# A change to a kernel

A Trainium2 kernel in raw Bass. Each change is traced through the code before it is run; then its result is given, and at the end why.

## The inputs

From the reference program:

~~~python
kernel_name = 'mk_gnn_resnorm_d2_gnn_r32_7a5b5e'
~~~

The reference program's inputs, by name, type and shape:

~~~text
x: float32 [625, 256]
src: int32 [20625]
dst: int32 [20625]
edge_attr_256: float32 [20625, 256]
edge_attr_64: float32 [20625, 64]
L0_gnn_We1: float32 [256, 512]
L0_gnn_be1: float32 [512]
L0_gnn_We2: float32 [512, 256]
L0_gnn_be2: float32 [256]
L0_gnn_Wn1: float32 [256, 512]
L0_gnn_bn1: float32 [512]
L0_gnn_Wn2: float32 [512, 256]
L0_gnn_bn2: float32 [256]
L0_gnn_eps: float32 [1]
L1_gnn_W1: float32 [320, 256]
L1_gnn_b1: float32 [256]
L1_gnn_W2: float32 [256, 256]
L1_gnn_b2: float32 [256]
L1_gnn_Wg: float32 [320, 256]
L1_gnn_bg: float32 [256]
L1_gnn_gamma: float32 [256]
L1_gnn_beta: float32 [256]
~~~

## The kernel

This version passes the check below. Parts that the changes do not touch are left out, as marked.

~~~python
from contextlib import ExitStack
import concourse.bass as bass
from concourse import mybir
F32 = mybir.dt.float32
F32R = mybir.dt.float32r
BF16 = mybir.dt.bfloat16
I32 = mybir.dt.int32
U32 = mybir.dt.uint32
ALU = mybir.AluOpType
ACT = mybir.ActivationFunctionType
AX = mybir.AxisListType
P = 128
NODES = 625
NT = 5
NP = NODES // NT
NHALF = (320, 305)
EDGES = 20625
BLK = 512
TPB = BLK // P
NBLK = -(-EDGES // BLK)
TILES = NBLK * TPB
FULL_TILES = EDGES // P
TAIL = EDGES - FULL_TILES * P
D = 256
KD = D // P
HID = 512
KH = HID // P
DE = 64
WIN = 64
NWIN = -(-NODES // WIN)
ACC = NODES + WIN - 1
LN_EPS = 1e-5
PAD_DST = -100000
LAG = 5
PAIRS = (NBLK - LAG) // 2
assert LAG + 2 * PAIRS == NBLK and 2 * DE == P
def run_steps(eng, step, last, first=0, pairs=PAIRS):
    for b in range(first, LAG):
        step(b, b // 2, b % 2)
    with eng.Fori(0, pairs) as i:
        step(2 * i + LAG, i + LAG // 2, LAG % 2)
        step(2 * i + LAG + 1, i + (LAG + 1) // 2, (LAG + 1) % 2)
    for b in range(LAG + 2 * pairs, last + 1):
        step(b, b // 2, b % 2)
def at_least(b, k):
    return b >= k if isinstance(b, int) else True
def inside(b):
    return 0 <= b < NBLK if isinstance(b, int) else True
def gnn_two_layers(nc, x, xT, src, dst, dst_first, efT, eaT, We1, be1, We2, be2, Wn1, bn1, Wn2, bn2, eps,
                   W1, b1, W2, b2, Wg, bg, gamma, beta, out):
    with ExitStack() as ctx:
        def sb(name, shape, dt=F32):
            return ctx.enter_context(nc.sbuf_tensor(name, shape, dt))
        def sem(name):
            return ctx.enter_context(nc.semaphore(name))
        def two(name):
            return [sem(name + "0"), sem(name + "1")]
        xtab = nc.dram_tensor("xtab", [NODES, D], F32, kind="Internal").ap()
        ptab = nc.dram_tensor("ptab", [NODES, 2 * D], F32, kind="Internal").ap()
# ... lines 60 to 63 left out
        we1 = [sb(f"we1_{n}", [P, KD, HID], F32R) for n in "hl"]
        we2 = [sb(f"we2_{n}", [P, KH, D], F32R) for n in "hl"]
        w2 = [sb(f"w2_{n}", [P, KD, D], F32R) for n in "hl"]
        wp_hi = sb("wp_hi", [P, 2 * D], F32R)
        wp = sb("wp", [P, 2 * D], F32R)
# ... lines 69 to 75 left out
        be1c = sb("be1c", [P, KH])
# ... lines 77 to 96 left out
        src_all = sb("src_all", [P, TILES], I32)
        src_slot = sb("src_slot", [P, 2, TPB], I32)
        turn = sb("turn", [1, 1])
        dst_i = sb("dst_i", [P, TILES], I32)
        dst_f = sb("dst_f", [P, TILES])
        dst_r = sb("dst_r", [P, TILES])
# ... lines 103 to 107 left out
        iota = sb("iota", [P, NWIN * WIN])
        raw = sb("raw", [P, 2, KD, BLK])
        xh = sb("xh", [P, 2, KD, BLK], F32R)
        xl = sb("xl", [P, 2, KD, BLK], F32R)
        hh = sb("hh", [P, 2, KH, BLK], F32R)
        hl = sb("hl", [P, 2, KH, BLK], F32R)
        hf = sb("hf", [P, 2, BLK])
        xg = sb("xg", [P, 2, TPB, 2 * D])
        mf_gate = sb("mf_gate", [P, 2, 2, TPB, D])
        mf = mf_gate[:, 0, :, :, :]
        gate = mf_gate[:, 1, :, :, :]
        mp = [sb(f"mp_{n}", [P, 2, TPB, D], BF16) for n in range(3)]
        r1T = xg[:, :, :, :].rearrange("p a t d -> p (a t d)")[:, 0:KH * NODES].rearrange("p (k n) -> p k n", k=KH)
        pt = mf_gate[0:NP, :, :, :, :].rearrange("p g a t d -> p (g a t d)")[:, 0:NT * 2 * D].rearrange("p (t d) -> p t d", t=NT)
        onehot = sb("onehot", [P, 2, TPB, WIN], BF16)
        bank = [ctx.enter_context(nc.psum_tensor(f"bank{i}", [P, 512], F32)) for i in range(8)]
# ... lines 124 to 129 left out
        L = [{n: sem(f"{n}_l{k}") for n in
# ... lines 131 to 133 left out
        loaded = [two("loaded_l0_"), two("loaded_l1_")]
        gathered = [two("gathered_l0_"), two("gathered_l1_")]
# ... lines 136 to 139 left out
        xt_mm, xt_done, p_mm, p_done, fin_mm, fin_done, res_done = (sem(n) for n in (
            "xt_mm", "xt_done", "p_mm", "p_done", "fin_mm", "fin_done", "res_done"))
        block = ctx.enter_context(nc.Block())
        def rows(w, n):
            return w.rearrange("(k p) n -> p k n", p=P)
        @block.sync
        def _(sp):
            def load0(b, half, q):
                if at_least(b, 2):
                    sp.wait_ge(L[0]["lo_done"], b - 1)
                sp.dma_start(raw[:, q, :, :], efT[:, :, bass.ds(b * BLK, BLK)]).then_inc(loaded[0][q], 16)
            def load1(b, half, q):
                if at_least(b, 2):
                    sp.wait_ge(L[1]["lo_done"], b - 1)
                else:
                    sp.wait_ge(L[0]["lo_done"], NBLK)
                sp.dma_start(raw[0:DE, q, 0, :], eaT[:, bass.ds(b * BLK, BLK)]).then_inc(loaded[1][q], 16)
                sp.dma_start(raw[DE:P, q, 0, :], eaT[:, bass.ds(b * BLK, BLK)]).then_inc(loaded[1][q], 16)
            load0(0, 0, 0)
            sp.dma_start(we1_raw[:, :, :], rows(We1, HID)).then_inc(s_we1, 16)
            sp.dma_start(we2_raw[:, :, :], rows(We2, D)).then_inc(s_we2, 16)
# ... lines 161 to 192 left out
        def _(pool):
# ... lines 194 to 201 left out
            nc.gpsimd.affine_select(out=ident[:, :], in_=ident[:, :], compare_op=ALU.not_equal, fill=1.0, base=0,
                                    pattern=[[-1, P]], channel_multiplier=1).then_inc(pool_const, 1)
            def slots(k, b, q):
                nc.gpsimd.tensor_copy(src_slot[:, q, :], src_all[:, bass.ds(b * TPB, TPB)]).then_inc(L[k]["slot_done"], 1)
            def gather(k, b, half, q, table, width):
                if at_least(b, 2):
                    pool.wait_ge(L[k]["m_done" if k == 0 else "gate_in"], 2 * (b - 1))
                    if k == 1:
                        pool.wait_ge(L[1]["h_mm"], KD * (b - 1))
                pool.wait_ge(L[k]["slot_done"], b + 1)
                nc.gpsimd.tensor_tensor(turn[:, :], iota[0:1, 0:1], iota[0:1, 0:1], ALU.subtract)
                for t in range(TPB):
                    nc.gpsimd.indirect_dma_start(
                        xg[:, q, t, 0:width], None, table,
                        bass.IndirectOffsetOnAxis(ap=src_slot[:, q, t:t + 1].bitcast(U32), axis=0),
                    ).then_inc(gathered[k][q], 16)
                if at_least(b, 1):
                    pool.wait_ge(gathered[k][1 - q], 64 * (half + (q == 1)))
                if not isinstance(b, int) or b + 1 < NBLK:
                    slots(k, b + 1, 1 - q)
                else:
                    slots(k, 0, 1 - q)
            def lo(k, b, q, n):
                pool.wait_ge(L[k]["hi_done"], b + 1)
                if at_least(b, 2):
                    pool.wait_ge(L[k]["h_mm" if k == 0 else "u_mm"], (b - 1) * (KH if k == 0 else 2))
                elif k == 1:
                    pool.wait_ge(L[0]["h_mm"], NBLK * KH)
                nc.gpsimd.tensor_tensor(xl[:, q, 0:n, :], raw[:, q, 0:n, :], xh[:, q, 0:n, :].bitcast(F32),
                                        ALU.subtract).then_inc(L[k]["lo_done"], 1)
            def step0(b, half, q):
                gather(0, b, half, q, xtab, D)
                if not isinstance(b, int) or b + 2 < NBLK:
                    lo(0, b + 2, q, KD)
# ... lines 236 to 239 left out
            pool.wait_ge(s_xtab, 16)
            run_steps(pool, step0, NBLK - 1, pairs=PAIRS - 1)
            def part2_last(b, q):
                pool.wait_ge(L[1]["mp1_done"], 2 * b + 2)
                nc.gpsimd.tensor_tensor(mp[2][:, q, TPB - 1, :], mf[:, q, TPB - 1, :], mp[1][:, q, TPB - 1, :],
                                        ALU.subtract).then_inc(L[1]["mp2_pool"], 1)
            def step1(b, half, q):
                if not isinstance(b, int) or b + 1 < NBLK:
                    gather(1, b + 1, half + (q == 1), 1 - q, ptab, 2 * D)
                if inside(b - 2):
                    part2_last(b - 2, q)
                if not isinstance(b, int) or b + 1 < NBLK:
                    lo(1, b + 1, 1 - q, 1)
            pool.wait_ge(gathered[0][0], 64 * ((NBLK + 1) // 2))
            pool.wait_ge(L[0]["slot_done"], NBLK + 1)
            slots(1, 0, 0)
            lo(1, 0, 0, 1)
            pool.wait_ge(L[0]["m_done"], 2 * NBLK)
            pool.wait_ge(s_ptab, 16)
            gather(1, 0, 0, 0, ptab, 2 * D)
            run_steps(pool, step1, NBLK + 1, pairs=PAIRS - 1)
        @block.scalar
        def _(act):
            def hi(k, b, half, q, n):
                act.wait_ge(loaded[k][q], (16 if k == 0 else 32) * (half + 1))
                if at_least(b, 2):
                    act.wait_ge(L[k]["h_mm" if k == 0 else "u_mm"], (b - 1) * (KH if k == 0 else 2))
                    act.wait_ge(L[k]["lo_done"], b - 1)
                elif k == 1:
                    act.wait_ge(L[0]["h_mm"], NBLK * KH)
                nc.scalar.activation(xh[:, q, 0:n, :], raw[:, q, 0:n, :], ACT.Copy).then_inc(L[k]["hi_done"], 1)
            hi(0, 0, 0, 0, KD)
            act.wait_ge(s_we1, 16)
            nc.scalar.activation(we1[0][:, :, :], we1_raw[:, :, :], ACT.Copy).then_inc(hi_w, 1)
# ... lines 274 to 278 left out
            hi(0, 1, 0, 1, KD)
            act.wait_ge(s_small, 48)
            def h_chunk(b, q, m):
                n = TPB * b + m
                act.wait_ge(L[0]["h_mm"], n + 1)
                if at_least(b, 2):
                    act.wait_ge(L[0]["z_mm"], 2 * (b - 1))
                nc.scalar.activation(hh[:, q, m, :], bank[m][:, :], ACT.Relu, bias=be1c[:, m:m + 1])
                if m >= 2 or at_least(b, 1):
                    act.wait_ge(L[0]["hl_done"], n - 1)
                nc.scalar.activation(hf[:, m % 2, :], bank[m][:, :], ACT.Relu, bias=be1c[:, m:m + 1]).then_inc(L[0]["h_evac"], 1)
            def part0(k, b, q, c):
                tiles = slice(2 * c, 2 * c + 2)
                act.wait_ge(L[k]["m_done"], 2 * b + c + 1)
                if at_least(b, 2):
                    act.wait_ge(L[k]["summed"], b - 1)
                elif k == 1:
                    act.wait_ge(L[0]["summed"], NBLK)
                nc.scalar.activation(mp[0][:, q, tiles, :], mf[:, q, tiles, :],
                                     ACT.Relu if k == 0 else ACT.Copy).then_inc(L[k]["mp0_done"], 1)
            def part1(k, b, q, c):
                tiles = slice(2 * c, 2 * c + 2)
                act.wait_ge(L[k]["rest_done"], 2 * b + c + 1)
                nc.scalar.activation(mp[1][:, q, tiles, :], mf[:, q, tiles, :], ACT.Copy).then_inc(L[k]["mp1_done"], 1)
            def step0(b, half, q):
                if inside(b - 2):
                    part0(0, b - 2, q, 1)
                if inside(b):
                    h_chunk(b, q, 0)
                if inside(b - 2):
                    part1(0, b - 2, q, 1)
                if inside(b):
                    for m in range(1, KH):
                        h_chunk(b, q, m)
                if inside(b - 1):
                    part0(0, b - 1, 1 - q, 0)
                if not isinstance(b, int) or b + 2 < NBLK:
                    hi(0, b + 2, half + 1, q, KD)
                if inside(b - 1):
                    part1(0, b - 1, 1 - q, 0)
# ... lines 319 to 330 left out
            def roots(k):
                act.wait_ge(ln, k)
                nc.scalar.activation(sd[:, :], mv[:, :, 1], ACT.Sqrt).then_inc(sq, 1)
            roots(1)
            def gates(b, q):
                act.wait_ge(L[1]["gate_in"], 2 * (b + 1))
                nc.scalar.activation(gate[:, q, :, :], gate[:, q, :, :], ACT.Sigmoid).then_inc(L[1]["gate_done"], 1)
            def rh(b, q, k):
                act.wait_ge(L[1]["h_mm"], KD * b + k + 1)
                if at_least(b, 2):
                    act.wait_ge(L[1]["z_mm"], 2 * (b - 1))
                nc.scalar.activation(hh[:, q, k, :], bank[k][:, :], ACT.Relu).then_inc(L[1]["rh_done"], 1)
            def step1(b, half, q):
                if inside(b):
                    rh(b, q, 0)
                if inside(b - 2):
                    part1(1, b - 2, q, 1)
                if inside(b):
                    rh(b, q, 1)
                if inside(b - 1):
                    gates(b - 1, 1 - q)
                if not isinstance(b, int) or b + 1 < NBLK:
                    hi(1, b + 1, half + (q == 1), 1 - q, 1)
                if inside(b - 1):
                    part0(1, b - 1, 1 - q, 0)
                    part0(1, b - 1, 1 - q, 1)
                    part1(1, b - 1, 1 - q, 0)
            run_steps(act, step1, NBLK + 1, pairs=PAIRS - 1)
            roots(2)
            roots(3)
        @block.tensor
        def _(pe):
            pe.wait_ge(prep, 2)
            nc.tensor.matmul(bank[6][:, 0:NBLK], ones1[0:1, :], first_f[0:1, :], start=True, stop=True).then_inc(base_ps, 1)
            def scatter(k, b, q, gen):
                S = L[k]
                pe.wait_ge(S["mp2_done"], 2 * b + 2)
                if k == 1:
                    pe.wait_ge(S["mp2_pool"], b + 1)
                for w in range(NWIN if gen else 1):
                    n = NWIN * b + w if gen else b
                    u = w % 2 if gen else q
                    pe.wait_ge(S["oh_done"], n + 1)
                    if at_least(b, 2) or w >= 2 or (gen and at_least(b, 1)):
                        pe.wait_ge(S["acc_done"], n - 1)
                    for f in range(KD):
                        for t in range(TPB):
                            for part, m in enumerate(mp):
                                mm = nc.tensor.matmul(bank[6 + u][:, f * WIN:(f + 1) * WIN], m[:, q, t, f * P:(f + 1) * P],
                                                      onehot[:, u, t, :], start=(t == 0 and part == 0),
                                                      stop=(t == TPB - 1 and part == len(mp) - 1))
                    mm.then_inc(S["summed" if w == (NWIN - 1 if gen else 0) else "window_mm"], 1)
            def h_mm(b, q):
                pe.wait_ge(L[0]["hi_done"], b + 1)
                pe.wait_ge(L[0]["lo_done"], b + 1)
                for m in range(KH):
                    if at_least(b, 1):
                        pe.wait_ge(L[0]["h_evac"], TPB * (b - 1) + m + 1)
                    passes = [(k, w, v) for k in range(KD) for w, v in ((0, xh), (0, xl), (1, xh))]
                    for n, (k, w, v) in enumerate(passes):
                        mm = nc.tensor.matmul(bank[m][:, :], we1[w][:, k, m * P:(m + 1) * P], v[:, q, k, :],
                                              start=(n == 0), stop=(n == len(passes) - 1))
                    mm.then_inc(L[0]["h_mm"], 1)
            def z_mm(b, q):
                pe.wait_ge(L[0]["hl_done"], TPB * (b + 1))
                for c in range(2):
                    if at_least(b, 1):
                        pe.wait_ge(L[0]["m_done"], 2 * (b - 1) + c + 1)
                    for t in (2 * c, 2 * c + 1):
# ... lines 400 to 404 left out
            def layer0(gen):
                def step(b, half, q):
                    if inside(b):
                        h_mm(b, q)
                    if inside(b - 1):
                        z_mm(b - 1, 1 - q)
                    if inside(b - 2):
                        scatter(0, b - 2, q, gen)
                run_steps(pe, step, NBLK + 1, first=1)
# ... lines 414 to 458 left out
                                          start=(k == 0), stop=(k == KD - 1))
                mm.then_inc(p_mm, 1)
            def th_mm(b, half, q):
                pe.wait_ge(gathered[1][q], 64 * (half + 1))
                for k in range(KD):
                    if at_least(b, 1):
                        pe.wait_ge(L[1]["rl_done"], KD * (b - 1) + k + 1)
                    for t in range(TPB):
                        nc.tensor.matmul(bank[k][:, t * P:(t + 1) * P], xg[:, q, t, k * P:(k + 1) * P], ident[:, :],
                                         is_transpose=True, start=(t == 0), stop=False, skip_group_check=True)
                    if k == 0:
                        pe.wait_ge(L[1]["hi_done"], b + 1)
                        pe.wait_ge(L[1]["lo_done"], b + 1)
                    for n, v in enumerate((xh, xl)):
                        mm = nc.tensor.matmul(bank[k][:, :], wp[:, k * P:(k + 1) * P], v[:, q, 0, :],
                                              start=False, stop=(n == 1), skip_group_check=True)
                    mm.then_inc(L[1]["h_mm"], 1)
            def u_mm(b, q):
                for c in range(2):
                    if at_least(b, 1):
                        pe.wait_ge(L[1]["gate_in"], 2 * (b - 1) + c + 1)
                    for t in (2 * c, 2 * c + 1):
                        for n, v in enumerate((xh, xl)):
                            mm = nc.tensor.matmul(bank[2 + c][:, (t % 2) * D:(t % 2 + 1) * D], v[:, q, 0, t * P:(t + 1) * P],
                                                  wp[:, D:2 * D], start=(n == 0), stop=(n == 1))
                    mm.then_inc(L[1]["u_mm"], 1)
# ... lines 485 to 496 left out
            def layer1(gen):
                def step(b, half, q):
                    if inside(b):
                        th_mm(b, half, q)
                        u_mm(b, q)
                    if inside(b - 1):
                        for t in range(TPB):
                            c_tile(b - 1, 1 - q, t)
                    if inside(b - 2):
                        scatter(1, b - 2, q, gen)
                run_steps(pe, step, NBLK + 1)
# ... lines 508 to 521 left out
        def _(dve):
            nprep = [0]
            def p_step(ins):
                nprep[0] += 1
                ins.then_inc(prep, 1)
                dve.wait_ge(prep, nprep[0])
# ... lines 528 to 538 left out
            nc.vector.tensor_tensor(we2[1][:, :, :], we2_raw[:, :, :], we2[0][:, :, :].bitcast(F32), ALU.subtract).then_inc(lo_w, 1)
            p_step(nc.vector.tensor_copy(dst_f[:, :], dst_i[:, :]))
            dve.wait_ge(base_ps, 1)
            p_step(nc.vector.tensor_tensor(dst_r[:, :].rearrange("p (b t) -> p b t", t=TPB),
                                           dst_f[:, :].rearrange("p (b t) -> p b t", t=TPB),
                                           bank[6][:, 0:NBLK].rearrange("p (b o) -> p b o", o=1).broadcast_to([P, NBLK, TPB]), ALU.subtract))
            p_step(nc.vector.tensor_scalar(clamp[:, :], dst_r[:, :], 0.0, float(WIN - 1), ALU.max, ALU.min))
            p_step(nc.vector.tensor_tensor(clamp[:, :], clamp[:, :], dst_r[:, :], ALU.not_equal))
            p_step(nc.vector.tensor_reduce(off[:, :], clamp[:, 0:FULL_TILES], AX.X, ALU.add))
            p_step(nc.vector.tensor_tensor(off[0:TAIL, :], off[0:TAIL, :], clamp[0:TAIL, FULL_TILES:FULL_TILES + 1], ALU.add))
            nc.vector.memset(acc[:, :, :], 0.0).then_inc(acc_zero, 1)
            def window_multiplied(S, b, gen, w):
                if w == (NWIN - 1 if gen else 0):
                    dve.wait_ge(S["summed"], b + 1)
                else:
                    dve.wait_ge(S["window_mm"], (NWIN - 1) * b + w + 1)
            def one_hot(k, b, q, gen, w=0):
                S = L[k]
                n = NWIN * b + w if gen else b
                u = w % 2 if gen else q
                if gen and w >= 2:
                    window_multiplied(S, b, gen, w - 2)
                elif gen and at_least(b, 1):
                    window_multiplied(S, b - 1, gen, NWIN - 2 + w)
                elif at_least(b, 2) and not gen:
                    window_multiplied(S, b - 2, gen, 0)
                which = dst_f if gen else dst_r
                nc.vector.tensor_tensor(
                    onehot[:, u, :, :],
                    iota[:, w * WIN:(w + 1) * WIN].rearrange("p (o w) -> p o w", o=1).broadcast_to([P, TPB, WIN]),
                    which[:, bass.ds(b * TPB, TPB)].rearrange("p (t o) -> p t o", o=1).broadcast_to([P, TPB, WIN]),
                    ALU.is_equal).then_inc(S["oh_done"], 1)
            def add_window(k, b, q, gen, w=0):
                S = L[k]
                n = NWIN * b + w if gen else b
                u = w % 2 if gen else q
                window_multiplied(S, b, gen, w)
                if w >= 1 or at_least(b, 1):
                    dve.wait_ge(S["acc_done"], n)
                else:
                    dve.wait_ge(acc_zero, k + 1)
                first = w * WIN if gen else dve.value_load(first_i[0:1, bass.ds(b, 1)], min_val=0, max_val=NODES - 1)
                width = min(WIN, ACC - w * WIN) if gen else WIN
                where = acc[:, :, first:first + width] if gen else acc[:, :, bass.ds(first, WIN)]
                nc.vector.tensor_tensor(
                    where, where, bank[6 + u][:, 0:KD * WIN].rearrange("p (f w) -> p f w", f=KD)[:, :, 0:width],
                    ALU.add).then_inc(S["acc_done"], 1)
            def scatter_all(k, b, q):
                for w in range(NWIN):
                    one_hot(k, b, q, True, w)
                    add_window(k, b, q, True, w)
            def hl_chunk(b, q, m):
                n = TPB * b + m
                dve.wait_ge(L[0]["h_evac"], n + 1)
                if at_least(b, 2):
                    dve.wait_ge(L[0]["z_mm"], 2 * (b - 1))
                nc.vector.tensor_tensor(hl[:, q, m, :], hf[:, m % 2, :], hh[:, q, m, :].bitcast(F32), ALU.subtract).then_inc(L[0]["hl_done"], 1)
            def m0(b, half, q, c):
                dve.wait_ge(L[0]["z_mm"], 2 * b + c + 1)
                if c == 0:
                    dve.wait_ge(gathered[0][q], 64 * (half + 1))
                nc.vector.tensor_tensor(mf[:, q, 2 * c:2 * c + 2, :], bank[4 + c][:, :].rearrange("p (t d) -> p t d", t=2),
                                        xg[:, q, 2 * c:2 * c + 2, 0:D], ALU.add).then_inc(L[0]["m_done"], 1)
            def rest(k, b, q, c):
                tiles = slice(2 * c, 2 * c + 2)
                dve.wait_ge(L[k]["mp0_done"], 2 * b + c + 1)
                m = mf[:, q, tiles, :]
                if k == 0:
                    ins = nc.vector.scalar_tensor_tensor(out=m, in0=m, scalar=0.0, in1=mp[0][:, q, tiles, :], op0=ALU.max, op1=ALU.subtract)
                else:
                    ins = nc.vector.tensor_tensor(m, m, mp[0][:, q, tiles, :], ALU.subtract)
                ins.then_inc(L[k]["rest_done"], 1)
            def part2(k, b, q, c):
                tiles = slice(2 * c, 2 * c + 2)
                dve.wait_ge(L[k]["mp1_done"], 2 * b + c + 1)
                if k == 1 and c == 1:
                    tiles = slice(TPB - 2, TPB - 1)
                nc.vector.tensor_tensor(mp[2][:, q, tiles, :], mf[:, q, tiles, :], mp[1][:, q, tiles, :],
                                        ALU.subtract).then_inc(L[k]["mp2_done"], 1)
            def layer0(gen):
                def step(b, half, q):
                    if inside(b - 2):
                        rest(0, b - 2, q, 1)
                        if not gen:
                            one_hot(0, b - 2, q, gen)
                    if inside(b):
                        hl_chunk(b, q, 0)
                    if inside(b - 2):
                        part2(0, b - 2, q, 1)
                    if inside(b):
                        for m in range(1, KH):
                            hl_chunk(b, q, m)
                    if inside(b - 1):
                        hb = half - (q == 0)
                        m0(b - 1, hb, 1 - q, 0)
                        rest(0, b - 1, 1 - q, 0)
                        m0(b - 1, hb, 1 - q, 1)
                        part2(0, b - 1, 1 - q, 0)
                    if inside(b - 2):
                        if gen:
                            scatter_all(0, b - 2, q)
                        else:
                            add_window(0, b - 2, q, gen)
                run_steps(dve, step, NBLK + 1, first=1)
# ... lines 643 to 701 left out
            def gate_sum(b, half, q, c):
                dve.wait_ge(L[1]["u_mm"], 2 * b + c + 1)
                if c == 0:
                    dve.wait_ge(gathered[1][q], 64 * (half + 1))
                nc.vector.tensor_tensor(gate[:, q, 2 * c:2 * c + 2, :], bank[2 + c][:, :].rearrange("p (t d) -> p t d", t=2),
                                        xg[:, q, 2 * c:2 * c + 2, D:2 * D], ALU.add).then_inc(L[1]["gate_in"], 1)
            def rl(b, q, k):
                dve.wait_ge(L[1]["rh_done"], KD * b + k + 1)
                if at_least(b, 2):
                    dve.wait_ge(L[1]["z_mm"], 2 * (b - 1))
                nc.vector.scalar_tensor_tensor(out=hl[:, q, k, :], in0=bank[k][:, :], scalar=0.0, in1=hh[:, q, k, :].bitcast(F32),
                                               op0=ALU.max, op1=ALU.subtract).then_inc(L[1]["rl_done"], 1)
            def m1(b, q, c):
                dve.wait_ge(L[1]["z_mm"], 2 * b + c + 1)
                dve.wait_ge(L[1]["gate_done"], b + 1)
                if at_least(b, 2):
                    dve.wait_ge(L[1]["mp2_pool"], b - 1)
                nc.vector.tensor_tensor(mf[:, q, 2 * c:2 * c + 2, :], bank[4 + c][:, :].rearrange("p (t d) -> p t d", t=2),
                                        gate[:, q, 2 * c:2 * c + 2, :], ALU.mult).then_inc(L[1]["m_done"], 1)
            def layer1(gen):
                def step(b, half, q):
                    if inside(b):
                        rl(b, q, 0)
                    if inside(b - 2):
                        part2(1, b - 2, q, 1)
                    if inside(b):
                        rl(b, q, 1)
                        gate_sum(b, half, q, 0)
                        gate_sum(b, half, q, 1)
                    if inside(b - 1):
                        m1(b - 1, 1 - q, 0)
                        m1(b - 1, 1 - q, 1)
                        if not gen:
                            one_hot(1, b - 1, 1 - q, gen)
                        rest(1, b - 1, 1 - q, 0)
                    if inside(b - 3) and not gen:
                        add_window(1, b - 3, 1 - q, gen)
                    if inside(b - 1):
                        rest(1, b - 1, 1 - q, 1)
                        part2(1, b - 1, 1 - q, 0)
                    if inside(b - 2) and gen:
                        scatter_all(1, b - 2, q)
# ... lines 744 to 762 left out
def kernel(**inputs):
    import numpy as np
    import concourse.bacc as bacc
    from concourse.bass_utils import run_bass_kernel_spmd
    a = {k: np.ascontiguousarray(v) for k, v in inputs.items()}
    pad = NBLK * BLK - EDGES
    def edge_tiles(v, fill):
        return np.ascontiguousarray(np.concatenate([v, np.full(pad, fill, v.dtype)]).reshape(TILES, P).T)
    def edges_last(v):
        return np.ascontiguousarray(np.concatenate([v, np.zeros((pad, v.shape[1]), v.dtype)]).T)
    l0, l1 = "L0_gnn_", "L1_gnn_"
    arrays = {
        "x": a["x"], "xT": np.ascontiguousarray(a["x"].T),
        "src": edge_tiles(a["src"], 0), "dst": edge_tiles(a["dst"], PAD_DST),
        "dst_first": np.ascontiguousarray(a["dst"][::BLK])[None, :],
        "efT": np.ascontiguousarray(edges_last(a["edge_attr_256"]).reshape(KD, P, NBLK * BLK).transpose(1, 0, 2)),
        "eaT": edges_last(a["edge_attr_64"]),
        "We1": a[l0 + "We1"], "be1": np.ascontiguousarray(a[l0 + "be1"].reshape(KH, P).T),
        "We2": a[l0 + "We2"], "be2": a[l0 + "be2"],
# ... lines 782 to 788 left out
    aps = [nc.dram_tensor(k, v.shape, mybir.dt.from_np(v.dtype), kind="ExternalInput").ap() for k, v in arrays.items()]
    aps.append(nc.dram_tensor("out_0", (NODES, D), F32, kind="ExternalOutput").ap())
# ... lines 791 to 794 left out
~~~

## The check

Each version is built for the chip and then run in the instruction-level simulator with its race detector on. The run must end, and the outputs must be finite and agree with the reference within bounds. A version can fail by a data race, a semaphore race, a deadlock, NaN or inf, wrong values, a read of memory that it has not written, or a refusal by the build. The simulator fills memory that was never written with NaN and refuses most reads of bytes that still belong to an earlier tile. The race detector takes semaphore waits and drains, with what follows from them, as order. Queue order serves between TensorE's matmuls and transposes, except in the row-tile case below; on another engine it does not order a compute instruction's write after an earlier compute instruction's read, whatever the distance. It also counts as data races, when nothing orders them, two engines on one PSUM bank and 32-partition quadrant, reads included; two matmuls from different row tiles of one tiling mode into one bank and quadrant; and two Pool instructions in which different Q7 cores both read or both write the same 16 partitions, the cores being counted from each operand's start partition. A wait on an engine's compute instruction covers its earlier compute instructions. Most reads of SBUF or PSUM bytes last written under another tensor's name are refused, padding included.

## Change 1, to the kernel above

~~~diff
--- before.py
+++ after.py
@@ -18,7 +18,8 @@
 BLK = 512
 TPB = BLK // P
 NBLK = -(-EDGES // BLK)
-TILES = NBLK * TPB
+LAST_TILES = -(-(EDGES - (NBLK - 1) * BLK) // (2 * P)) * 2
+TILES = (NBLK - 1) * TPB + LAST_TILES
 FULL_TILES = EDGES // P
 TAIL = EDGES - FULL_TILES * P
 D = 256
@@ -32,8 +33,8 @@
 LN_EPS = 1e-5
 PAD_DST = -100000
 LAG = 5
-PAIRS = (NBLK - LAG) // 2
-assert LAG + 2 * PAIRS == NBLK and 2 * DE == P
+PAIRS = (NBLK - LAG) // 2 - 1
+assert LAG + 2 * PAIRS == NBLK - 2 and 2 * DE == P and TPB == 4
 def run_steps(eng, step, last, first=0, pairs=PAIRS):
     for b in range(first, LAG):
         step(b, b // 2, b % 2)
@@ -46,6 +47,10 @@
     return b >= k if isinstance(b, int) else True
 def inside(b):
     return 0 <= b < NBLK if isinstance(b, int) else True
+def tiles_of(b):
+    return LAST_TILES if isinstance(b, int) and b == NBLK - 1 else TPB
+def pairs_of(b):
+    return tiles_of(b) // 2
 def gnn_two_layers(nc, x, xT, src, dst, dst_first, efT, eaT, We1, be1, We2, be2, Wn1, bn1, Wn2, bn2, eps,
                    W1, b1, W2, b2, Wg, bg, gamma, beta, out):
     with ExitStack() as ctx:
@@ -140,6 +145,8 @@
         xt_mm, xt_done, p_mm, p_done, fin_mm, fin_done, res_done = (sem(n) for n in (
             "xt_mm", "xt_done", "p_mm", "p_done", "fin_mm", "fin_done", "res_done"))
         block = ctx.enter_context(nc.Block())
+        def all_gathered(b, half):
+            return 64 * half + 16 * tiles_of(b)
         def rows(w, n):
             return w.rearrange("(k p) n -> p k n", p=P)
         @block.sync
@@ -147,14 +154,14 @@
             def load0(b, half, q):
                 if at_least(b, 2):
                     sp.wait_ge(L[0]["lo_done"], b - 1)
-                sp.dma_start(raw[:, q, :, :], efT[:, :, bass.ds(b * BLK, BLK)]).then_inc(loaded[0][q], 16)
+                sp.dma_start(raw[:, q, :, 0:tiles_of(b) * P], efT[:, :, bass.ds(b * BLK, tiles_of(b) * P)]).then_inc(loaded[0][q], 16)
             def load1(b, half, q):
                 if at_least(b, 2):
                     sp.wait_ge(L[1]["lo_done"], b - 1)
                 else:
                     sp.wait_ge(L[0]["lo_done"], NBLK)
-                sp.dma_start(raw[0:DE, q, 0, :], eaT[:, bass.ds(b * BLK, BLK)]).then_inc(loaded[1][q], 16)
-                sp.dma_start(raw[DE:P, q, 0, :], eaT[:, bass.ds(b * BLK, BLK)]).then_inc(loaded[1][q], 16)
+                sp.dma_start(raw[0:DE, q, 0, 0:tiles_of(b) * P], eaT[:, bass.ds(b * BLK, tiles_of(b) * P)]).then_inc(loaded[1][q], 16)
+                sp.dma_start(raw[DE:P, q, 0, 0:tiles_of(b) * P], eaT[:, bass.ds(b * BLK, tiles_of(b) * P)]).then_inc(loaded[1][q], 16)
             load0(0, 0, 0)
             sp.dma_start(we1_raw[:, :, :], rows(We1, HID)).then_inc(s_we1, 16)
             sp.dma_start(we2_raw[:, :, :], rows(We2, D)).then_inc(s_we2, 16)
@@ -202,7 +209,7 @@
             nc.gpsimd.affine_select(out=ident[:, :], in_=ident[:, :], compare_op=ALU.not_equal, fill=1.0, base=0,
                                     pattern=[[-1, P]], channel_multiplier=1).then_inc(pool_const, 1)
             def slots(k, b, q):
-                nc.gpsimd.tensor_copy(src_slot[:, q, :], src_all[:, bass.ds(b * TPB, TPB)]).then_inc(L[k]["slot_done"], 1)
+                nc.gpsimd.tensor_copy(src_slot[:, q, 0:tiles_of(b)], src_all[:, bass.ds(b * TPB, tiles_of(b))]).then_inc(L[k]["slot_done"], 1)
             def gather(k, b, half, q, table, width):
                 if at_least(b, 2):
                     pool.wait_ge(L[k]["m_done" if k == 0 else "gate_in"], 2 * (b - 1))
@@ -210,7 +217,7 @@
                         pool.wait_ge(L[1]["h_mm"], KD * (b - 1))
                 pool.wait_ge(L[k]["slot_done"], b + 1)
                 nc.gpsimd.tensor_tensor(turn[:, :], iota[0:1, 0:1], iota[0:1, 0:1], ALU.subtract)
-                for t in range(TPB):
+                for t in range(tiles_of(b)):
                     nc.gpsimd.indirect_dma_start(
                         xg[:, q, t, 0:width], None, table,
                         bass.IndirectOffsetOnAxis(ap=src_slot[:, q, t:t + 1].bitcast(U32), axis=0),
@@ -227,7 +234,8 @@
                     pool.wait_ge(L[k]["h_mm" if k == 0 else "u_mm"], (b - 1) * (KH if k == 0 else 2))
                 elif k == 1:
                     pool.wait_ge(L[0]["h_mm"], NBLK * KH)
-                nc.gpsimd.tensor_tensor(xl[:, q, 0:n, :], raw[:, q, 0:n, :], xh[:, q, 0:n, :].bitcast(F32),
+                e = tiles_of(b) * P
+                nc.gpsimd.tensor_tensor(xl[:, q, 0:n, 0:e], raw[:, q, 0:n, 0:e], xh[:, q, 0:n, 0:e].bitcast(F32),
                                         ALU.subtract).then_inc(L[k]["lo_done"], 1)
             def step0(b, half, q):
                 gather(0, b, half, q, xtab, D)
@@ -240,8 +248,9 @@
             pool.wait_ge(s_xtab, 16)
             run_steps(pool, step0, NBLK - 1, pairs=PAIRS - 1)
             def part2_last(b, q):
-                pool.wait_ge(L[1]["mp1_done"], 2 * b + 2)
-                nc.gpsimd.tensor_tensor(mp[2][:, q, TPB - 1, :], mf[:, q, TPB - 1, :], mp[1][:, q, TPB - 1, :],
+                pool.wait_ge(L[1]["mp1_done"], 2 * b + pairs_of(b))
+                t = tiles_of(b) - 1
+                nc.gpsimd.tensor_tensor(mp[2][:, q, t, :], mf[:, q, t, :], mp[1][:, q, t, :],
                                         ALU.subtract).then_inc(L[1]["mp2_pool"], 1)
             def step1(b, half, q):
                 if not isinstance(b, int) or b + 1 < NBLK:
@@ -250,11 +259,11 @@
                     part2_last(b - 2, q)
                 if not isinstance(b, int) or b + 1 < NBLK:
                     lo(1, b + 1, 1 - q, 1)
-            pool.wait_ge(gathered[0][0], 64 * ((NBLK + 1) // 2))
+            pool.wait_ge(gathered[0][0], all_gathered(NBLK - 1, (NBLK - 1) // 2))
             pool.wait_ge(L[0]["slot_done"], NBLK + 1)
             slots(1, 0, 0)
             lo(1, 0, 0, 1)
-            pool.wait_ge(L[0]["m_done"], 2 * NBLK)
+            pool.wait_ge(L[0]["m_done"], 2 * (NBLK - 1) + pairs_of(NBLK - 1))
             pool.wait_ge(s_ptab, 16)
             gather(1, 0, 0, 0, ptab, 2 * D)
             run_steps(pool, step1, NBLK + 1, pairs=PAIRS - 1)
@@ -267,7 +276,8 @@
                     act.wait_ge(L[k]["lo_done"], b - 1)
                 elif k == 1:
                     act.wait_ge(L[0]["h_mm"], NBLK * KH)
-                nc.scalar.activation(xh[:, q, 0:n, :], raw[:, q, 0:n, :], ACT.Copy).then_inc(L[k]["hi_done"], 1)
+                e = tiles_of(b) * P
+                nc.scalar.activation(xh[:, q, 0:n, 0:e], raw[:, q, 0:n, 0:e], ACT.Copy).then_inc(L[k]["hi_done"], 1)
             hi(0, 0, 0, 0, KD)
             act.wait_ge(s_we1, 16)
             nc.scalar.activation(we1[0][:, :, :], we1_raw[:, :, :], ACT.Copy).then_inc(hi_w, 1)
@@ -279,14 +289,15 @@
             hi(0, 1, 0, 1, KD)
             act.wait_ge(s_small, 48)
             def h_chunk(b, q, m):
-                n = TPB * b + m
+                n = KH * b + m
                 act.wait_ge(L[0]["h_mm"], n + 1)
                 if at_least(b, 2):
                     act.wait_ge(L[0]["z_mm"], 2 * (b - 1))
-                nc.scalar.activation(hh[:, q, m, :], bank[m][:, :], ACT.Relu, bias=be1c[:, m:m + 1])
+                e = tiles_of(b) * P
+                nc.scalar.activation(hh[:, q, m, 0:e], bank[m][:, 0:e], ACT.Relu, bias=be1c[:, m:m + 1])
                 if m >= 2 or at_least(b, 1):
                     act.wait_ge(L[0]["hl_done"], n - 1)
-                nc.scalar.activation(hf[:, m % 2, :], bank[m][:, :], ACT.Relu, bias=be1c[:, m:m + 1]).then_inc(L[0]["h_evac"], 1)
+                nc.scalar.activation(hf[:, m % 2, 0:e], bank[m][:, 0:e], ACT.Relu, bias=be1c[:, m:m + 1]).then_inc(L[0]["h_evac"], 1)
             def part0(k, b, q, c):
                 tiles = slice(2 * c, 2 * c + 2)
                 act.wait_ge(L[k]["m_done"], 2 * b + c + 1)
@@ -301,11 +312,12 @@
                 act.wait_ge(L[k]["rest_done"], 2 * b + c + 1)
                 nc.scalar.activation(mp[1][:, q, tiles, :], mf[:, q, tiles, :], ACT.Copy).then_inc(L[k]["mp1_done"], 1)
             def step0(b, half, q):
-                if inside(b - 2):
+                second = inside(b - 2) and pairs_of(b - 2) == 2
+                if second:
                     part0(0, b - 2, q, 1)
                 if inside(b):
                     h_chunk(b, q, 0)
-                if inside(b - 2):
+                if second:
                     part1(0, b - 2, q, 1)
                 if inside(b):
                     for m in range(1, KH):
@@ -333,17 +345,19 @@
                 nc.scalar.activation(sd[:, :], mv[:, :, 1], ACT.Sqrt).then_inc(sq, 1)
             roots(1)
             def gates(b, q):
-                act.wait_ge(L[1]["gate_in"], 2 * (b + 1))
-                nc.scalar.activation(gate[:, q, :, :], gate[:, q, :, :], ACT.Sigmoid).then_inc(L[1]["gate_done"], 1)
+                act.wait_ge(L[1]["gate_in"], 2 * b + pairs_of(b))
+                n = tiles_of(b)
+                nc.scalar.activation(gate[:, q, 0:n, :], gate[:, q, 0:n, :], ACT.Sigmoid).then_inc(L[1]["gate_done"], 1)
             def rh(b, q, k):
                 act.wait_ge(L[1]["h_mm"], KD * b + k + 1)
                 if at_least(b, 2):
                     act.wait_ge(L[1]["z_mm"], 2 * (b - 1))
-                nc.scalar.activation(hh[:, q, k, :], bank[k][:, :], ACT.Relu).then_inc(L[1]["rh_done"], 1)
+                e = tiles_of(b) * P
+                nc.scalar.activation(hh[:, q, k, 0:e], bank[k][:, 0:e], ACT.Relu).then_inc(L[1]["rh_done"], 1)
             def step1(b, half, q):
                 if inside(b):
                     rh(b, q, 0)
-                if inside(b - 2):
+                if inside(b - 2) and pairs_of(b - 2) == 2:
                     part1(1, b - 2, q, 1)
                 if inside(b):
                     rh(b, q, 1)
@@ -353,7 +367,8 @@
                     hi(1, b + 1, half + (q == 1), 1 - q, 1)
                 if inside(b - 1):
                     part0(1, b - 1, 1 - q, 0)
-                    part0(1, b - 1, 1 - q, 1)
+                    if pairs_of(b - 1) == 2:
+                        part0(1, b - 1, 1 - q, 1)
                     part1(1, b - 1, 1 - q, 0)
             run_steps(act, step1, NBLK + 1, pairs=PAIRS - 1)
             roots(2)
@@ -364,7 +379,8 @@
             nc.tensor.matmul(bank[6][:, 0:NBLK], ones1[0:1, :], first_f[0:1, :], start=True, stop=True).then_inc(base_ps, 1)
             def scatter(k, b, q, gen):
                 S = L[k]
-                pe.wait_ge(S["mp2_done"], 2 * b + 2)
+                if k == 0 or pairs_of(b) == 2:
+                    pe.wait_ge(S["mp2_done"], 2 * b + pairs_of(b))
                 if k == 1:
                     pe.wait_ge(S["mp2_pool"], b + 1)
                 for w in range(NWIN if gen else 1):
@@ -374,26 +390,27 @@
                     if at_least(b, 2) or w >= 2 or (gen and at_least(b, 1)):
                         pe.wait_ge(S["acc_done"], n - 1)
                     for f in range(KD):
-                        for t in range(TPB):
+                        for t in range(tiles_of(b)):
                             for part, m in enumerate(mp):
                                 mm = nc.tensor.matmul(bank[6 + u][:, f * WIN:(f + 1) * WIN], m[:, q, t, f * P:(f + 1) * P],
                                                       onehot[:, u, t, :], start=(t == 0 and part == 0),
-                                                      stop=(t == TPB - 1 and part == len(mp) - 1))
+                                                      stop=(t == tiles_of(b) - 1 and part == len(mp) - 1))
                     mm.then_inc(S["summed" if w == (NWIN - 1 if gen else 0) else "window_mm"], 1)
             def h_mm(b, q):
                 pe.wait_ge(L[0]["hi_done"], b + 1)
                 pe.wait_ge(L[0]["lo_done"], b + 1)
+                e = tiles_of(b) * P
                 for m in range(KH):
                     if at_least(b, 1):
-                        pe.wait_ge(L[0]["h_evac"], TPB * (b - 1) + m + 1)
+                        pe.wait_ge(L[0]["h_evac"], KH * (b - 1) + m + 1)
                     passes = [(k, w, v) for k in range(KD) for w, v in ((0, xh), (0, xl), (1, xh))]
                     for n, (k, w, v) in enumerate(passes):
-                        mm = nc.tensor.matmul(bank[m][:, :], we1[w][:, k, m * P:(m + 1) * P], v[:, q, k, :],
+                        mm = nc.tensor.matmul(bank[m][:, 0:e], we1[w][:, k, m * P:(m + 1) * P], v[:, q, k, 0:e],
                                               start=(n == 0), stop=(n == len(passes) - 1))
                     mm.then_inc(L[0]["h_mm"], 1)
             def z_mm(b, q):
-                pe.wait_ge(L[0]["hl_done"], TPB * (b + 1))
-                for c in range(2):
+                pe.wait_ge(L[0]["hl_done"], KH * (b + 1))
+                for c in range(pairs_of(b)):
                     if at_least(b, 1):
                         pe.wait_ge(L[0]["m_done"], 2 * (b - 1) + c + 1)
                     for t in (2 * c, 2 * c + 1):
@@ -459,22 +476,23 @@
                                           start=(k == 0), stop=(k == KD - 1))
                 mm.then_inc(p_mm, 1)
             def th_mm(b, half, q):
-                pe.wait_ge(gathered[1][q], 64 * (half + 1))
+                pe.wait_ge(gathered[1][q], all_gathered(b, half))
+                e = tiles_of(b) * P
                 for k in range(KD):
                     if at_least(b, 1):
                         pe.wait_ge(L[1]["rl_done"], KD * (b - 1) + k + 1)
-                    for t in range(TPB):
+                    for t in range(tiles_of(b)):
                         nc.tensor.matmul(bank[k][:, t * P:(t + 1) * P], xg[:, q, t, k * P:(k + 1) * P], ident[:, :],
                                          is_transpose=True, start=(t == 0), stop=False, skip_group_check=True)
                     if k == 0:
                         pe.wait_ge(L[1]["hi_done"], b + 1)
                         pe.wait_ge(L[1]["lo_done"], b + 1)
                     for n, v in enumerate((xh, xl)):
-                        mm = nc.tensor.matmul(bank[k][:, :], wp[:, k * P:(k + 1) * P], v[:, q, 0, :],
+                        mm = nc.tensor.matmul(bank[k][:, 0:e], wp[:, k * P:(k + 1) * P], v[:, q, 0, 0:e],
                                               start=False, stop=(n == 1), skip_group_check=True)
                     mm.then_inc(L[1]["h_mm"], 1)
             def u_mm(b, q):
-                for c in range(2):
+                for c in range(pairs_of(b)):
                     if at_least(b, 1):
                         pe.wait_ge(L[1]["gate_in"], 2 * (b - 1) + c + 1)
                     for t in (2 * c, 2 * c + 1):
@@ -500,7 +518,7 @@
                         th_mm(b, half, q)
                         u_mm(b, q)
                     if inside(b - 1):
-                        for t in range(TPB):
+                        for t in range(tiles_of(b - 1)):
                             c_tile(b - 1, 1 - q, t)
                     if inside(b - 2):
                         scatter(1, b - 2, q, gen)
@@ -539,9 +557,12 @@
             nc.vector.tensor_tensor(we2[1][:, :, :], we2_raw[:, :, :], we2[0][:, :, :].bitcast(F32), ALU.subtract).then_inc(lo_w, 1)
             p_step(nc.vector.tensor_copy(dst_f[:, :], dst_i[:, :]))
             dve.wait_ge(base_ps, 1)
-            p_step(nc.vector.tensor_tensor(dst_r[:, :].rearrange("p (b t) -> p b t", t=TPB),
-                                           dst_f[:, :].rearrange("p (b t) -> p b t", t=TPB),
-                                           bank[6][:, 0:NBLK].rearrange("p (b o) -> p b o", o=1).broadcast_to([P, NBLK, TPB]), ALU.subtract))
+            full = (NBLK - 1) * TPB
+            nc.vector.tensor_tensor(dst_r[:, 0:full].rearrange("p (b t) -> p b t", t=TPB),
+                                    dst_f[:, 0:full].rearrange("p (b t) -> p b t", t=TPB),
+                                    bank[6][:, 0:NBLK - 1].rearrange("p (b o) -> p b o", o=1).broadcast_to([P, NBLK - 1, TPB]), ALU.subtract)
+            p_step(nc.vector.tensor_tensor(dst_r[:, full:TILES], dst_f[:, full:TILES],
+                                           bank[6][:, NBLK - 1:NBLK].broadcast_to([P, LAST_TILES]), ALU.subtract))
             p_step(nc.vector.tensor_scalar(clamp[:, :], dst_r[:, :], 0.0, float(WIN - 1), ALU.max, ALU.min))
             p_step(nc.vector.tensor_tensor(clamp[:, :], clamp[:, :], dst_r[:, :], ALU.not_equal))
             p_step(nc.vector.tensor_reduce(off[:, :], clamp[:, 0:FULL_TILES], AX.X, ALU.add))
@@ -554,7 +575,7 @@
                     dve.wait_ge(S["window_mm"], (NWIN - 1) * b + w + 1)
             def one_hot(k, b, q, gen, w=0):
                 S = L[k]
-                n = NWIN * b + w if gen else b
+                nt = tiles_of(b)
                 u = w % 2 if gen else q
                 if gen and w >= 2:
                     window_multiplied(S, b, gen, w - 2)
@@ -564,9 +585,9 @@
                     window_multiplied(S, b - 2, gen, 0)
                 which = dst_f if gen else dst_r
                 nc.vector.tensor_tensor(
-                    onehot[:, u, :, :],
-                    iota[:, w * WIN:(w + 1) * WIN].rearrange("p (o w) -> p o w", o=1).broadcast_to([P, TPB, WIN]),
-                    which[:, bass.ds(b * TPB, TPB)].rearrange("p (t o) -> p t o", o=1).broadcast_to([P, TPB, WIN]),
+                    onehot[:, u, 0:nt, :],
+                    iota[:, w * WIN:(w + 1) * WIN].rearrange("p (o w) -> p o w", o=1).broadcast_to([P, nt, WIN]),
+                    which[:, bass.ds(b * TPB, nt)].rearrange("p (t o) -> p t o", o=1).broadcast_to([P, nt, WIN]),
                     ALU.is_equal).then_inc(S["oh_done"], 1)
             def add_window(k, b, q, gen, w=0):
                 S = L[k]
@@ -588,15 +609,15 @@
                     one_hot(k, b, q, True, w)
                     add_window(k, b, q, True, w)
             def hl_chunk(b, q, m):
-                n = TPB * b + m
-                dve.wait_ge(L[0]["h_evac"], n + 1)
+                e = tiles_of(b) * P
+                dve.wait_ge(L[0]["h_evac"], KH * b + m + 1)
                 if at_least(b, 2):
                     dve.wait_ge(L[0]["z_mm"], 2 * (b - 1))
-                nc.vector.tensor_tensor(hl[:, q, m, :], hf[:, m % 2, :], hh[:, q, m, :].bitcast(F32), ALU.subtract).then_inc(L[0]["hl_done"], 1)
+                nc.vector.tensor_tensor(hl[:, q, m, 0:e], hf[:, m % 2, 0:e], hh[:, q, m, 0:e].bitcast(F32), ALU.subtract).then_inc(L[0]["hl_done"], 1)
             def m0(b, half, q, c):
                 dve.wait_ge(L[0]["z_mm"], 2 * b + c + 1)
                 if c == 0:
-                    dve.wait_ge(gathered[0][q], 64 * (half + 1))
+                    dve.wait_ge(gathered[0][q], all_gathered(b, half))
                 nc.vector.tensor_tensor(mf[:, q, 2 * c:2 * c + 2, :], bank[4 + c][:, :].rearrange("p (t d) -> p t d", t=2),
                                         xg[:, q, 2 * c:2 * c + 2, 0:D], ALU.add).then_inc(L[0]["m_done"], 1)
             def rest(k, b, q, c):
@@ -611,19 +632,20 @@
             def part2(k, b, q, c):
                 tiles = slice(2 * c, 2 * c + 2)
                 dve.wait_ge(L[k]["mp1_done"], 2 * b + c + 1)
-                if k == 1 and c == 1:
-                    tiles = slice(TPB - 2, TPB - 1)
+                if k == 1 and c == pairs_of(b) - 1:
+                    tiles = slice(2 * c, 2 * c + 1)
                 nc.vector.tensor_tensor(mp[2][:, q, tiles, :], mf[:, q, tiles, :], mp[1][:, q, tiles, :],
                                         ALU.subtract).then_inc(L[k]["mp2_done"], 1)
             def layer0(gen):
                 def step(b, half, q):
-                    if inside(b - 2):
+                    second = inside(b - 2) and pairs_of(b - 2) == 2
+                    if second:
                         rest(0, b - 2, q, 1)
-                        if not gen:
-                            one_hot(0, b - 2, q, gen)
+                    if inside(b - 2) and not gen:
+                        one_hot(0, b - 2, q, gen)
                     if inside(b):
                         hl_chunk(b, q, 0)
-                    if inside(b - 2):
+                    if second:
                         part2(0, b - 2, q, 1)
                     if inside(b):
                         for m in range(1, KH):
@@ -632,7 +654,8 @@
                         hb = half - (q == 0)
                         m0(b - 1, hb, 1 - q, 0)
                         rest(0, b - 1, 1 - q, 0)
-                        m0(b - 1, hb, 1 - q, 1)
+                        if pairs_of(b - 1) == 2:
+                            m0(b - 1, hb, 1 - q, 1)
                         part2(0, b - 1, 1 - q, 0)
                     if inside(b - 2):
                         if gen:
@@ -702,14 +725,15 @@
             def gate_sum(b, half, q, c):
                 dve.wait_ge(L[1]["u_mm"], 2 * b + c + 1)
                 if c == 0:
-                    dve.wait_ge(gathered[1][q], 64 * (half + 1))
+                    dve.wait_ge(gathered[1][q], all_gathered(b, half))
                 nc.vector.tensor_tensor(gate[:, q, 2 * c:2 * c + 2, :], bank[2 + c][:, :].rearrange("p (t d) -> p t d", t=2),
                                         xg[:, q, 2 * c:2 * c + 2, D:2 * D], ALU.add).then_inc(L[1]["gate_in"], 1)
             def rl(b, q, k):
                 dve.wait_ge(L[1]["rh_done"], KD * b + k + 1)
                 if at_least(b, 2):
                     dve.wait_ge(L[1]["z_mm"], 2 * (b - 1))
-                nc.vector.scalar_tensor_tensor(out=hl[:, q, k, :], in0=bank[k][:, :], scalar=0.0, in1=hh[:, q, k, :].bitcast(F32),
+                e = tiles_of(b) * P
+                nc.vector.scalar_tensor_tensor(out=hl[:, q, k, 0:e], in0=bank[k][:, 0:e], scalar=0.0, in1=hh[:, q, k, 0:e].bitcast(F32),
                                                op0=ALU.max, op1=ALU.subtract).then_inc(L[1]["rl_done"], 1)
             def m1(b, q, c):
                 dve.wait_ge(L[1]["z_mm"], 2 * b + c + 1)
@@ -722,22 +746,25 @@
                 def step(b, half, q):
                     if inside(b):
                         rl(b, q, 0)
-                    if inside(b - 2):
+                    if inside(b - 2) and pairs_of(b - 2) == 2:
                         part2(1, b - 2, q, 1)
                     if inside(b):
                         rl(b, q, 1)
                         gate_sum(b, half, q, 0)
-                        gate_sum(b, half, q, 1)
+                        if pairs_of(b) == 2:
+                            gate_sum(b, half, q, 1)
                     if inside(b - 1):
                         m1(b - 1, 1 - q, 0)
-                        m1(b - 1, 1 - q, 1)
+                        if pairs_of(b - 1) == 2:
+                            m1(b - 1, 1 - q, 1)
                         if not gen:
                             one_hot(1, b - 1, 1 - q, gen)
                         rest(1, b - 1, 1 - q, 0)
                     if inside(b - 3) and not gen:
                         add_window(1, b - 3, 1 - q, gen)
                     if inside(b - 1):
-                        rest(1, b - 1, 1 - q, 1)
+                        if pairs_of(b - 1) == 2:
+                            rest(1, b - 1, 1 - q, 1)
                         part2(1, b - 1, 1 - q, 0)
                     if inside(b - 2) and gen:
                         scatter_all(1, b - 2, q)
@@ -765,7 +792,7 @@
     import concourse.bacc as bacc
     from concourse.bass_utils import run_bass_kernel_spmd
     a = {k: np.ascontiguousarray(v) for k, v in inputs.items()}
-    pad = NBLK * BLK - EDGES
+    pad = TILES * P - EDGES
     def edge_tiles(v, fill):
         return np.ascontiguousarray(np.concatenate([v, np.full(pad, fill, v.dtype)]).reshape(TILES, P).T)
     def edges_last(v):
@@ -775,7 +802,7 @@
         "x": a["x"], "xT": np.ascontiguousarray(a["x"].T),
         "src": edge_tiles(a["src"], 0), "dst": edge_tiles(a["dst"], PAD_DST),
         "dst_first": np.ascontiguousarray(a["dst"][::BLK])[None, :],
-        "efT": np.ascontiguousarray(edges_last(a["edge_attr_256"]).reshape(KD, P, NBLK * BLK).transpose(1, 0, 2)),
+        "efT": np.ascontiguousarray(edges_last(a["edge_attr_256"]).reshape(KD, P, TILES * P).transpose(1, 0, 2)),
         "eaT": edges_last(a["edge_attr_64"]),
         "We1": a[l0 + "We1"], "be1": np.ascontiguousarray(a[l0 + "be1"].reshape(KH, P).T),
         "We2": a[l0 + "We2"], "be2": a[l0 + "be2"],
~~~

### Trace

1. The diff, in order.
   - Constants: LAST_TILES, TILES and PAIRS change, the assert changes, and `tiles_of`, `pairs_of` are new.
   - `all_gathered` is new. load0 and load1 shorten the `raw` DMA.
   - Pool: slots, gather and lo shorten. part2_last takes its tile from `tiles_of(b)`. Two totals change, on `gathered[0][0]` and `m_done`.
   - ScalarE: hi, h_chunk, gates and rh shorten. Second-half part0 and part1 become conditional.
   - TensorE: scatter's `mp2_done` wait becomes conditional. h_mm, z_mm, th_mm, u_mm and the c_tile loop shorten.
   - VectorE: dst_r splits in two. one_hot, hl_chunk and rl shorten. m0, rest, m1, gate_sum and part2 drop second halves, and part2's layer-1 slice moves.
   - Host: pad and the efT shape.

2. Constants. NBLK = ceil(20625/512) = 41. The last block starts at 20480 and holds 145 edges, so LAST_TILES = ceil(145/256)*2 = 2 and TILES = 162. PAIRS = 18 - 1 = 17, and 5 + 34 = 39 = NBLK - 2, so the assert holds. FULL_TILES = 161 and TAIL = 17, so column 161 of `clamp` exists.

3. Can a symbolic trip touch block 40 as if it were full? The default loop covers b = 5..38, then 39 and later are integers. With `PAIRS - 1` = 16 it covers 5..36, so in layer 0 Pool's `lo(0, b + 2, q, KD)` reaches 38 and its `slots(k, b + 1, 1 - q)` reaches 37. Block 40 comes from the integer step b = 38. Layer 1's `b + 1` likewise reaches 37 in the loop. The run_steps calls of SyncE, ScalarE layer 0 and VectorE layer 1 are in omitted lines. No visible case is wrong.

4. Input bounds. efT's last axis is 162*128 = 20736; load0(40) takes 20480..20736 into `raw[:, 0, :, 0:256]`. hi, lo and h_mm use e = 256, so no wider read of new bytes occurs. `src_all[:, 160:162]` fits 162 columns, and gather(40) reads only slots 0 and 1, both written by slots(40).

5. Gather counts. `gathered[k][0]` gets 64 for each of blocks 0, 2, ..., 38 (20 blocks, 1280) plus 2*16 = 32 from block 40: 1312. `all_gathered(40, 20)` = 1280 + 32 = 1312, reachable and exact. For b = 39, half = 19 on side 1: 19*64 + 64 = 1280, which matches its 20 odd blocks.

6. Layer 0 counts at the end. Step 41: m0(40, 0) takes m_done from 80 to 81; the m0(40, 1) call is skipped. part0 waits 81, rest waits mp0_done 81, part1 waits rest_done 81, part2 waits mp1_done 81 and raises mp2_done to 81. Step 42 skips the second halves. scatter(0, 40) waits `2 * b + pairs_of(b)` = 81. Pool's layer change waits m_done 2*40 + 1 = 81. hl_done and h_evac still count KH = 4 per block, and z_mm(40) waits 164. This chain ends.

7. dst_r. The first tensor_tensor carries no increment; the p_step on the second waits for it, and a wait on one compute instruction of an engine covers its earlier compute ones. Columns 0:160 and 160:162 together cover what `clamp` reads. Each instruction has one PSUM tensor input, within the PSUM rule in the Trainium skill that VectorE takes at most one. In one_hot the removed `n` is not used by the remaining lines; add_window keeps its own.

8. Layer 1 widths and counts. u_mm(40) runs c = 0 only, so u_mm and gate_in reach 81; gates(40) waits 81. th_mm writes `bank[k][:, 0:256]`, and rh and rl read the same 256 columns. gate_sum(40, 0) reads bank 2, filled by tiles 0 and 1. c_tile is left out; m1 waits z_mm 81, which fits one increment per pair, and is not pursued further.

9. Who writes mp[2] for layer 1, block 40? In part2, `if k == 1 and c == pairs_of(b) - 1` is true for c = 0, so `slice(2 * c, 2 * c + 1)` makes VectorE write tile 0 and raise mp2_done to 81. Pool's part2_last(40) writes t = 1 and raises mp2_pool to 41. So two engines each write one of the block's two tiles.

10. Does scatter(1, 40) wait for both? `if k == 0 or pairs_of(b) == 2` is false for k = 1, b = 40, so the mp2_done wait is absent. It waits `mp2_pool` >= 41, `oh_done` >= 41 and `acc_done` >= 39, then reads `m[:, q, t, ...]` with m = mp[2] for t = 0 and 1. Tile 0 is VectorE's.

11. Could mp2_pool cover VectorE's write? part2_last waits `mp1_done` >= 81, raised by ScalarE's part1(1, 40, 0, 0). VectorE's part2 waits the same value. The two run side by side, and Pool waits nothing that follows VectorE's part2.

12. Could oh_done or acc_done cover it? VectorE step 41 with gen false issues, in order: m1(40, 0), one_hot(1, 40), rest(1, 40, 0), add_window(1, 38), part2(1, 40, 0). oh_done 41 comes from one_hot(1, 40) and acc_done 39 from add_window(1, 38), both ahead of part2. A wait on them covers only earlier work. TensorE step 42 does no th_mm and no c_tile, since blocks 42 and 41 are not inside. Nothing orders the read of `mp[2][:, 0, 0, :]` after its write.

13. The general path differs: with gen true, one_hot(1, 40, w = 0) belongs to step 42, after part2 in step 41, so oh_done would cover it. The selecting lines are omitted. The narrow path needs each block's destinations within 64 nodes of its first; 20625 edges over 625 nodes average 33 per node, about 16 nodes a block if sorted, so the narrow path is what this layout is built for. For blocks 0..39 the mp2_done wait of 2b + 2 is still there.

14. Forecast. All traced counts meet, and no bound, shape or space problem appeared. The one fault is TensorE's read of VectorE's part of mp[2] in layer 1's last block, unordered on the narrow path on every schedule, because the only wait that could order it is skipped. The detector should report a data race even where the timing gives the right values. The remaining doubt is which path the inputs select.

Verdict before the run: it fails with a data race (chance of passing: 6 in 100).

### Result

The version failed with a data race.

~~~text
RaceCondition: Single-core race (core 0)
READ(mp_2) without proper synchronization with prior op WRITE(mp_2) which is DVE instruction #1041, but this READ is only synchronized with DVE instructions through #1040.
Prior Instruction I-10983 : DVE TensorTensor wait:S[mp1_done_l1]>=81 out=[dt.bfloat16@mp_2_set:[[2048, 128], [1, 256]]] in=[dt.float32@mf_gate_set:[[4096, 128], [1, 256]], dt.bfloat16@mp_1_set:[[2048, 128], [1, 256]]] op=AluOpType.subtract  update:S[mp2_done_l1]++1
Current Instruction I-6325 :  PE Matmult out=[dt.float32@bank6_set:[[512, 128], [1, 64]]] in=[dt.bfloat16@onehot_set:[[512, 128], [1, 64]], dt.bfloat16@mp_2_set:[[2048, 128], [1, 128]]] start_tensor_calc=False stop_tensor_calc=False tile_size=(128, 128) tile_position=(0, 0) 
~~~

## Trying a fix

Step 10 found this fault. The message's READ of mp_2 is the PE matmul of scatter(1, 40); the WRITE, DVE #1041 waiting mp1_done_l1 >= 81, is part2(1, 40, 0), which raises mp2_done_l1 to 81. The repair must restore that wait for every block.

~~~diff
--- before.py
+++ after.py
@@ -380,6 +380,5 @@
             def scatter(k, b, q, gen):
                 S = L[k]
-                if k == 0 or pairs_of(b) == 2:
-                    pe.wait_ge(S["mp2_done"], 2 * b + pairs_of(b))
+                pe.wait_ge(S["mp2_done"], 2 * b + pairs_of(b))
                 if k == 1:
                     pe.wait_ge(S["mp2_pool"], b + 1)
~~~

For block 40 the wait becomes mp2_done >= 81, which part2(1, 40, 0) reaches in VectorE step 41 without needing scatter(1, 40), so no deadlock arises. Other blocks keep 2b + 2. The wait puts the write of tile 0 before the matmuls, and mp2_pool covers tile 1. The remaining risk is a second race in the shortened tail, or in the lines left out, that the first report hid; the printed counts show none. Chance of passing: 88 in 100.

The patched version passed the check.

The pass shows that mp2_done reaches 81, so that the restored wait in scatter(1, 40) ends, and that the check finds no second race or deadlock behind the first; it does not show the result on a chip, where the patched version was not run. The patch cures the fault: the wait counts the write's own increment. It gives up only the unsafe early start, and the shortened block stays. The printed code shows no other place to mend.

## Why change 1 failed

The rule, that a wait on an engine's compute instruction covers its earlier compute instructions and nothing later, is the checker's. Before the change an unconditional wait on `2 * b + 2` protected TensorE's reads of mp[2] in every block; the change drops it for layer 1's block 40, where VectorE still writes tile 0. By the Trainium skill's architecture overview, engines run in parallel and synchronise only through semaphores, so a chip could multiply a stale tile 0 (not run).

The trace in hindsight. The forecast was right. Steps 10 to 12 decided it, and they hold. Recounted: TILES 162, PAIRS 17, efT end 20736, gathers 1312, m_done and mp1_done 81, mp2_pool 41, acc_done 39; all hold. Step 12's list omits `part2(1, b - 2, q, 1)` for block 39, which VectorE issues in step 41 ahead of m1(40, 0); the order that the step relies on stands. The result settles step 14's doubt about the path: the last covered DVE instruction is the one directly before the write, as on the narrow path; on the general path `oh_done` would have covered the write. Step 8 assumed one z_mm increment per pair, and steps 3 and 13 noted left-out run_steps calls and selecting lines; the patched version's pass supports the z_mm count and the left-out loop bounds in the simulator.

To carry over. When a shortened last block makes a wait conditional, list every engine that still writes the guarded buffer in that block, and check that at least one remaining wait is met only by a compute instruction of that engine at or after its write, or by one ordered after it.
